# A change to a kernel

A Trainium2 kernel in raw Bass. Each change is traced through the code before it is run; then its result is given, and at the end why.

## The inputs

From the reference program:

~~~python
kernel_name = 'mk_flamingo_gated_d4_seqx_r8_8bc4fb'
~~~

The reference program's inputs, by name, type and shape:

~~~text
x: float32 [16, 128, 256]
ctx_2048: float32 [16, 128, 256]
g_xattn: float32 [4]
g_ffn: float32 [4]
L0_xattn_ssm_kernel: float32 [16, 256]
L0_xattn_D: float32 [16]
L0_ffn_router_w: float32 [64, 256]
L0_ffn_gate_up_proj: float32 [64, 128, 256]
L0_ffn_down_proj: float32 [64, 256, 64]
L0_ffn_shared_gate_w: float32 [64, 256]
L0_ffn_shared_up_w: float32 [64, 256]
L0_ffn_shared_down_w: float32 [256, 64]
L0_ffn_shared_expert_gate_w: float32 [1, 256]
L1_xattn_Wq: float32 [256, 256]
L1_xattn_Wk: float32 [256, 256]
L1_xattn_Wv: float32 [256, 256]
L1_ffn_router_w: float32 [256, 8]
L1_ffn_w1: float32 [8, 256, 1024]
L1_ffn_w2: float32 [8, 512, 256]
L1_ffn_w_gate: float32 [256, 1024]
L1_ffn_w_up: float32 [256, 1024]
L1_ffn_w_down: float32 [1024, 256]
L2_xattn_Wq: float32 [256, 256]
L2_xattn_bq: float32 [256]
L2_xattn_Wkv: float32 [256, 512]
L2_xattn_bkv: float32 [512]
L2_xattn_Wp: float32 [256, 256]
L2_xattn_bp: float32 [256]
L2_ffn_W1: float32 [1024, 256]
L2_ffn_b1: float32 [1024]
L2_ffn_W2: float32 [256, 1024]
L2_ffn_b2: float32 [256]
L2_ffn_s_act1: float32 [1]
L2_ffn_s_act2: float32 [1]
L3_ffn_w1: float32 [1024, 256]
L3_ffn_w2: float32 [256, 1024]
~~~

## The kernel

This version passes the check below. Parts that the changes do not touch are left out, as marked.

~~~python
from contextlib import ExitStack, contextmanager
import numpy as np
import concourse.bass as bass
from concourse import mybir
F32 = mybir.dt.float32
F16 = mybir.dt.float16
BF16 = mybir.dt.bfloat16
ALU = mybir.AluOpType
ACT = mybir.ActivationFunctionType
AXX = mybir.AxisListType.X
P = 128
NB = 16
D = 256
KT = D // P
T = NB * P
# ... lines 16 to 19 left out
    sh = Shared()
    def sb(n, shape, dt=F32):
        return ctx.enter_context(nc.sbuf_tensor(n, shape, dt))
    sh.X = sb("X", [P, NB, D])
    sh.H = sb("H", [P, NB, D])
    sh.gates = sb("gates", [P, 8])
    graw = sb("graw", [P, 8])
    sh.eps = sb("eps", [P, 1])
    sh.ident = sb("ident", [P, P])
    sh.ident16 = sb("ident16", [P, P], BF16)
    sh.identh = sb("identh", [P, P], F16)
# ... lines 31 to 35 left out
        def _(sp):
            sp.dma_start(sh.X[:, :, :], x.rearrange("b p d -> p b d")).then_inc(s_load, 16)
            sp.dma_start(graw[:, 0:4], g_xattn.partition_broadcast(P)).then_inc(s_load, 16)
            sp.dma_start(graw[:, 4:8], g_ffn.partition_broadcast(P)).then_inc(s_load, 16)
        @block.gpsimd
        def _(pool):
            nc.gpsimd.memset(sh.eps[:, :], EPS).then_inc(s_set, 1)
            nc.gpsimd.memset(sh.ident[:, :], 0.0).then_inc(s_set, 1)
            pool.wait_ge(s_set, 2)
            nc.gpsimd.affine_select(out=sh.ident[:, :], in_=sh.ident[:, :], compare_op=ALU.not_equal, fill=1.0,
                                    base=0, pattern=[[-1, P]], channel_multiplier=1).then_inc(s_ident, 1)
        @block.vector
        def _(dve):
            dve.wait_ge(s_ident, 1)
            nc.vector.tensor_copy(sh.ident16[:, :], sh.ident[:, :])
            nc.vector.tensor_copy(sh.identh[:, :], sh.ident[:, :])
    sh.graw = graw
# ... lines 53 to 59 left out
        self.nc, self.sh = nc, sh
# ... lines 61 to 78 left out
    def tile(self, t):
        self.nc.vector.tensor_scalar(self.sh.H[:, bass.ds(t, 1), :], self.sh.X[:, bass.ds(t, 1), :],
                                     self.mv[:, bass.ds(t, 1), 0], self.rstd[:, bass.ds(t, 1)],
                                     ALU.subtract, ALU.mult).then_inc(self.s_norm, 1)
# ... lines 83 to 95 left out
def long_convolution(nc, sh, ctx_flip, ctxT_flip, ssm_pad, ssm_D):
    NH, HD = 16, 8
# ... lines 98 to 103 left out
    with ExitStack() as ctx:
        def sb(n, shape, dt=F32):
            return ctx.enter_context(nc.sbuf_tensor("conv_" + n, shape, dt))
        def sem(n):
            return nc.alloc_semaphore(name="conv_" + n)
# ... lines 109 to 118 left out
        rows = nc.dram_tensor("conv_rows", [4, NB, P, D], F16, kind="Internal").ap()
        s_rows = sem("rows")
        gate = sh.gates[:, 0:1]
        S = ctx.enter_context(nc.psum_tensor("conv_S", [P, 2, HG, 512], F32))
# ... lines 123 to 128 left out
        s_S, s_A, s_Y, s_res = sem("S"), sem("A"), sem("Y"), sem("res")
        norm = Layernorm(nc, ctx, sh, "conv_ln")
        with nc.Block() as block:
# ... lines 132 to 151 left out
            def _(act):
                make_gates(nc, sh, act)
                norm.scalar(act)
                act.wait_ge(s_kf, 16)
                nc.scalar.activation(parts[:, 2, :, :], kf[:, :, :], ACT.Copy).then_inc(s_hi, 1)
                norm.whole(act)
                nc.scalar.activation(parts[:, 0, :, :], sh.H[:, :, :], ACT.Copy).then_inc(s_hi, 1)
# ... lines 159 to 216 left out
            def _(pe):
                pe.sem_inc(s_S, 2 * NG)
                pe.sem_inc(s_Y, 2 * NG)
                def scores(b, par, g):
                    k = b * NG + g
                    pe.wait_ge(s_A, k + 1)
                    for i in range(HG):
                        h = head(g, i)
                        nc.tensor.matmul(S[:, g % 2, i, 0:D], kst[:, par, h, 0:P], qst[:, par, h, :], start=True, stop=True)
                        last = nc.tensor.matmul(S[:, g % 2, i, D:W], kst[:, par, h, P:D], qst[:, par, h, P:D], start=True, stop=True)
                    last.then_inc(s_S, 1)
                def values(b, par, g):
                    pe.wait_ge(s_A, b * NG + g + 3)
                    for i in range(HG):
                        h = head(g, i)
                        rows = slice(h // CG * 32, h // CG * 32 + 32)
# ... lines 233 to 256 left out
def copy_indexed(nc, out, in_):
    return nc.vector.tensor_scalar(out, in_, 1.0, None, ALU.mult)
class Transposed:
    PAIRS = NB // 2
    def __init__(self, nc, ctx, sh, name, norm=None):
        self.nc, self.sh, self.norm = nc, sh, norm
# ... lines 263 to 265 left out
        self.TP = ctx.enter_context(nc.psum_tensor(name + "_TP", [P, 2, 2, 8 * P], F16))
# ... lines 267 to 277 left out
    def transposes(self, slot, par):
        return self.TP[:, slot, par, 0:2 * KT * P].rearrange("p (a k c) -> p a k c", a=2, k=KT)
    def vector(self, dve):
        nc, sh = self.nc, self.sh
# ... lines 282 to 297 left out
        nc, sh = self.nc, self.sh
# ... lines 299 to 335 left out
        def _(sp):
            for step in steps:
                step.sync(sp)
        @block.scalar
        def _(act):
            for step in steps:
                step.scalar(act)
        @block.vector
        def _(dve):
            for step in steps:
                step.vector(dve)
        @block.tensor
        def _(pe):
            for step in steps:
                step.tensor(pe)
# ... lines 351 to 353 left out
        self.experts, self.top, self.tiles, self.rows, self.chunk = experts, top, tiles, rows, chunk
# ... lines 355 to 360 left out
        self.nc, self.sh, self.m, self.w = nc, sh, m, w
# ... lines 362 to 364 left out
        sh.W = ctx.enter_context(nc.sbuf_tensor(name, [P, m.tiles + 2 * m.chunk, 2, TW], F16))
# ... lines 366 to 389 left out
    def tile(self, f):
        return self.sh.W[:, f + 2 * self.m.chunk, :, :].rearrange("p a c -> p (a c)").bitcast(F32)
LOW = -1.0e30
TAKEN = -3.0e38
def route(nc, sh, m, hT, load, router, weights_T, name):
# ... lines 395 to 397 left out
    with ExitStack() as ctx:
        def sb(n, shape, dt=F32):
            return ctx.enter_context(nc.sbuf_tensor(f"{name}_{n}", shape, dt))
        def sem(n):
            return nc.alloc_semaphore(name=f"{name}_{n}")
# ... lines 403 to 421 left out
        with nc.Block() as block:
            @block.sync
            def _(sp):
                sp.dma_start(rw[:, :, :], router).then_inc(s_load, 16)
                load.sync(sp)
                load.landed(sp)
                sp.wait_ge(s_ct, 1)
                sp.dma_start(weights_T, combT[:, :]).then_inc(s_out, 16)
                sp.wait_ge(s_out, 16)
# ... lines 431 to 462 left out
            def _(dve):
                done = [0]
# ... lines 465 to 501 left out
def experts(nc, sh, m, load, weights_T, gate, name):
    CT = 512
    NC = T // CT
    NF = m.tiles
    uses = ((NF + 1) // 2, NF // 2)
    with ExitStack() as ctx:
        def sb(n, shape, dt=F32):
            return ctx.enter_context(nc.sbuf_tensor(f"{name}_{n}", shape, dt))
# ... lines 510 to 519 left out
        O = ctx.enter_context(nc.psum_tensor(name + "_O", [P, CT // P, D], F32))
        s_wb, s_G, s_U, s_sg, s_t1, s_a, s_hi, s_lo, s_O = map(sems2, ("wb", "G", "U", "sg", "t1", "a", "hi", "lo", "O"))
        s_res = nc.alloc_semaphore(name=name + "_res")
# ... lines 523 to 541 left out
        with nc.Block() as block:
            @block.sync
            def _(sp):
                def step(c, f, u, n):
                    sp.wait_ge(s_t1[u], n + 1)
                    for half in range(2):
                        src = weights_T[bass.ds(f * 2 + half, 1), bass.ds(c * CT, CT)].to_broadcast([P // 2, CT])
                        sp.dma_start(wb[half * 64:half * 64 + 64, u, :], src).then_inc(s_wb[u], 16)
                with sp.Fori(0, NC) as c:
                    steps(sp, c, lambda f, u, n: step(c, f, u, n))
            @block.scalar
            def _(act):
                def step(f, u, n, split=None):
                    act.wait_ge(s_G[u], n + 1)
                    nc.scalar.activation(sg[:, u, :], G[:, u, :], ACT.Silu).then_inc(s_sg[u], 1)
                    if split:
                        split(f + READY)
                    act.wait_ge(s_a[u], n + 2)
                    act.wait_ge(s_O[u], n + 1)
                    nc.scalar.activation(ap[:, u, 0, :], a[:, u, :], ACT.Copy).then_inc(s_hi[u], 1)
# ... lines 562 to 570 left out
            def _(dve):
                def step(f, u, n, split=None):
# ... lines 573 to 591 left out
                def output(c):
                    u = (NF - 1) % 2
                    dve.wait_ge(s_O[u], (c + 1) * uses[u] + 1)
                    xs = sh.X[:, bass.ds(c * (CT // P), CT // P), :]
                    nc.vector.scalar_tensor_tensor(out=xs, in0=O[:, :, :], scalar=gate, in1=xs, op0=ALU.mult,
                                                   op1=ALU.add).then_inc(s_res, 1)
# ... lines 598 to 648 left out
class LoadSplit:
    def __init__(self, nc, ctx, items, name):
        self.nc, self.items = nc, items
        self.s_load = [nc.alloc_semaphore(name=f"{name}_load{i}") for i in range(len(items))]
        self.s_hi = nc.alloc_semaphore(name=name + "_hi")
        self.stages = [ctx.enter_context(nc.sbuf_tensor(f"{name}_stage{i}", [P, src.shape[1]], F32)) for i, (_, src) in enumerate(items)]
    def sync(self, sp):
        for s_load, stage, (_, src) in zip(self.s_load, self.stages, self.items):
            sp.dma_start(stage[:, :], src).then_inc(s_load, 16)
    def scalar(self, act):
        for s_load, stage, (dst, _) in zip(self.s_load, self.stages, self.items):
# ... lines 660 to 662 left out
        for i, (stage, (dst, _)) in enumerate(zip(self.stages, self.items)):
# ... lines 664 to 667 left out
def rms_attention(nc, sh, ctxT, weights, gate):
    NH, HD = 32, 8
    SLOT = 32
    GH = P // SLOT
    NG = NH // GH
    HE = HD + 1
    with ExitStack() as ctx:
        def sb(n, shape, dt=F32):
            return ctx.enter_context(nc.sbuf_tensor("rms_" + n, shape, dt))
        def sem(n):
            return nc.alloc_semaphore(name="rms_" + n)
# ... lines 679 to 683 left out
        with ExitStack() as inner:
# ... lines 685 to 690 left out
            sq = inner.enter_context(nc.sbuf_tensor("rms_sq", [P, 2, 2 * D], F32))
            QK = inner.enter_context(nc.psum_tensor("rms_QK", [P, 2, 2, D], F32))
            V = inner.enter_context(nc.psum_tensor("rms_V", [P, 2, 512], F32))
            s_mm, s_sq, s_ev, s_v, s_qk = map(sem, ("mm", "sq", "red", "v", "qk"))
            with nc.Block() as block:
# ... lines 696 to 723 left out
                def _(dve):
                    dve.sem_inc(s_ev, 2)
                    dve.sem_inc(s_qk, 2)
                    with dve.Fori(0, NB // 2) as pair:
                        for par in range(2):
# ... lines 729 to 732 left out
                            nc.vector.reduce_sum(ss[:, t, :], sq[:, par, :].rearrange("p (g d) -> p g d", d=HD),
                                                 axis=AXX).then_inc(s_ev, 1)
# ... lines 735 to 740 left out
        qT = sb("qT", [P, 2, NG, P], F16)
        kT = sb("kT", [P, 2, NG, P], F16)
        E = sb("E", [P, 4, 2, NG // 2, P])
# ... lines 744 to 751 left out
        S = ctx.enter_context(nc.psum_tensor("rms_S", [P, 2, 2, NG // 2, P], F32))
        O = ctx.enter_context(nc.psum_tensor("rms_O", [P, 2, 512], F32))
        s_hi, s_lo, s_TQ, s_TK, s_qT, s_kT, s_S, s_E, s_El, s_vh, s_vl, s_O, s_osum, s_inv, s_on, s_res = map(sem, (
# ... lines 755 to 761 left out
        with nc.Block() as block:
            @block.gpsimd
            def _(pool):
                nc.gpsimd.memset(lift[:, :], float(np.log(1024.0)))
                nc.gpsimd.memset(eps6[:, :], 1e-6).then_inc(s_eps, 1)
                nc.gpsimd.memset(qs[:, :, :, :], 0.0).then_inc(s_zero, 1)
                nc.gpsimd.memset(ks[:, :, :, :], 0.0).then_inc(s_zero, 1)
                nc.gpsimd.memset(vx[:, :, :, 0, HD:HE], 1.0)
                nc.gpsimd.memset(vx[:, :, :, 1, HD:HE], 0.0)
                pool.wait_ge(s_vh, 1)
                nc.gpsimd.tensor_tensor(vx[:, :, :, 1, 0:HD], vf[:, :, :, :], vx[:, :, :, 0, 0:HD], ALU.subtract).then_inc(s_vl, 1)
            @block.tensor
            def _(pe):
# ... lines 775 to 777 left out
                def transposes(t, par):
                    pe.wait_ge(s_lo, t + 1)
                    for side, st, out, read, done in ((0, qs, TQ, s_qT, s_TQ), (1, ks, TK, s_kT, s_TK)):
                        pe.wait_ge(read, t + 1)
                        for g in range(NG):
                            last = nc.tensor.transpose(out[:, g, :], st[:, par, g * GH:(g + 1) * GH, :].rearrange("p h s -> p (h s)"), sh.identh[:, :])
                        last.then_inc(done, 1)
                def scores(t, par, r):
# ... lines 786 to 796 left out
                def values(t, par, r):
# ... lines 798 to 809 left out
                def tile(t, par, ahead):
                    for r in range(NR):
                        if r + 2 < NR:
                            scores(t, par, r + 2)
                        elif ahead >= 1:
                            scores(t + 1, 1 - par, r + 2 - NR)
                        if r == 1 and ahead >= 1:
                            transposes(t + 1, 1 - par)
                        values(t, par, r)
# ... lines 819 to 840 left out
                def tile(t, par, ahead):
                    for r in range(2, NR):
                        exponentials(t, r)
                    if ahead >= 1:
                        queries(t + 1, 1 - par)
                        exponentials(t + 1, 0)
                        exponentials(t + 1, 1)
# ... lines 848 to 852 left out
            def _(dve):
# ... lines 854 to 872 left out
                def output(t, par):
# ... lines 874 to 877 left out
                    nc.vector.tensor_tensor(osum[:, :, :].rearrange("p (b h) d -> p b h d", b=2), o[:, :, :, HE:2 * HE],
                                            osum[:, :, :].rearrange("p (b h) d -> p b h d", b=2), ALU.add).then_inc(s_osum, 1)
# ... lines 880 to 885 left out
                    nc.vector.scalar_tensor_tensor(out=sh.X[:, t, :], in0=on[:, par, :, :].rearrange("p h d -> p (h d)"),
                                                   scalar=gate, in1=sh.X[:, t, :], op0=ALU.mult, op1=ALU.add).then_inc(s_res, 1)
                def keys(t, par):
                    dve.wait_ge(s_TK, t + 3)
                    dve.wait_ge(s_S, t * NR + NR)
                    nc.vector.tensor_copy(kT[:, par, :, :], TK[:, :, :]).then_inc(s_kT, 1)
                def low(t, r):
                    dve.wait_ge(s_E, t * NR + r + 3)
# ... lines 894 to 916 left out
class TokensTransposed:
    def __init__(self, nc, ctx, sh, name, ints, ready):
        self.nc, self.sh, self.ints, self.ready = nc, sh, ints, ready
        self.s_T, self.s_read = (nc.alloc_semaphore(name=f"{name}_{n}") for n in ("T", "read"))
        self.TP = ctx.enter_context(nc.psum_tensor(name + "_TP", [P, 2, 4, P], F32))
    def scalar(self, act):
        act.sem_inc(self.s_read, 2)
        with act.Fori(0, NB // 4) as four:
            for i in range(4):
                t = four * 4 + i
                act.wait_ge(self.s_T, t + 1)
                self.nc.scalar.activation(self.sh.hT[:, 0, :, bass.ds(t * P, P)], self.TP[:, i % 2, 0:KT, :], ACT.Copy).then_inc(self.s_read, 1)
# ... lines 929 to 938 left out
def quantised_attention(nc, sh, a, gate):
    NH, HD = 16, 16
    SLOT = 2 * HD
    GH = P // SLOT
    NG = NH // GH
    HALF = T // 2
    KB = HALF // P
    LN255 = float(np.log(255.0))
    with ExitStack() as ctx:
        def sb(n, shape, dt=F32, where=ctx):
            return where.enter_context(nc.sbuf_tensor("qa_" + n, shape, dt))
        def sem(n):
            return nc.alloc_semaphore(name="qa_" + n)
        qT = sb("qT", [P, NG, T], F16)
        kT = sb("kT", [P, NG, T], F16)
        V = sb("V", [P, NB, D], BF16)
        neg_sq = sb("neg_sq", [P, NB, NH])
        sq = sb("sq", [P, NB, NH])
        svb = sb("svb", [P, D])
        bias = sb("bias", [P, 3, D])
        bv = sb("bv", [P, KT])
        wp = sb("wp", [P, 2, KT * D], F16)
        with ExitStack() as inner:
# ... lines 962 to 967 left out
            Y = sb("Y", [P, NB, D], F32, inner)
# ... lines 969 to 974 left out
            s_b, s_b4, s_mmk, s_mmq, s_mmv, s_evk, s_evq, s_evv, s_c, s_st, s_st1, s_st2, s_vi, s_Tk, s_Tq, s_Tv, s_tk, s_tq, s_tv, s_sv, s_out, s_in = map(sem, (
# ... lines 976 to 983 left out
            with nc.Block() as block:
                @block.sync
                def _(sp):
                    for i, x in enumerate(("bq", "bk", "bp")):
                        sp.dma_start(bias[:, i, :], a["qa_" + x].partition_broadcast(P)).then_inc(s_b, 16)
# ... lines 989 to 995 left out
                def _(pool):
                    pool.wait_ge(s_b4, 2)
                    nc.gpsimd.tensor_tensor(sh.X[:, :, :], sh.X[:, :, :], bias[:, 2, :].unsqueeze(1).to_broadcast([P, NB, D]), ALU.add)
                @block.tensor
                def _(pe):
# ... lines 1001 to 1012 left out
                    def transposes(groups, source, ident, s_T, s_t):
                        with pe.Fori(0, NB // 4) as four:
                            for i4 in range(4):
                                t, par = four * 4 + i4, i4 % 2
                                pe.wait_ge(s_t, t + 1)
                                for g in range(groups):
                                    last = nc.tensor.matmul(TR[:, par, g, :], source(g, t), ident, start=True, stop=True)
                                last.then_inc(s_T, 1)
                    project(lambda part, k, t: cT[:, part, bass.ds(t * P + k * T, P)], wk, s_evk, s_mmk)
                    for m in range(KT):
                        for c in range(4):
# ... lines 1024 to 1027 left out
                            for wpart, xpart in PRODUCTS:
                                for k in range(KT):
                                    last = nc.tensor.matmul(VP[:, n % 2, :], wv[:, wpart, k * D + m * P:k * D + (m + 1) * P],
                                                            cT[:, xpart, k * T + c * 512:k * T + (c + 1) * 512],
# ... lines 1032 to 1035 left out
                    project(lambda part, k, t: sh.hT[:, part, k, bass.ds(t * P, P)], wq, s_evq, s_mmq)
# ... lines 1037 to 1040 left out
                    transposes(KT, lambda m, t: ints[:, m, bass.ds(t * P, P)], sh.ident16[:, :], s_Tv, s_tv)
# ... lines 1042 to 1045 left out
                def _(act):
                    def transposed(groups, target, s_T, s_t):
                        with act.Fori(0, NB // 4) as four:
                            for i4 in range(4):
                                t, par = four * 4 + i4, i4 % 2
                                act.wait_ge(s_T, t + 1)
                                nc.scalar.activation(target(t), TR[:, par, 0:groups, :], ACT.Copy).then_inc(s_t, 1)
# ... lines 1053 to 1055 left out
                    for m in range(KT):
                        for c in range(4):
                            n = m * 4 + c
                            act.wait_ge(s_mmv, n + 1)
                            nc.scalar.activation(vT[:, m, c * 512:(c + 1) * 512], VP[:, n % 2, :], ACT.Identity,
                                                 bias=bv[:, m:m + 1]).then_inc(s_evv, 1)
                    transposed(NG, lambda t: kT[:, :, bass.ds(t * P, P)], s_Tk, s_tk)
                    transposed(KT, lambda t: V[:, t, :].rearrange("p (m c) -> p m c", m=KT), s_Tv, s_tv)
                    act.wait_ge(s_st1, 1)
                    nc.scalar.activation(stack[:, :, :, HD:SLOT].rearrange("p t h s -> p (t h) s"),
                                         stack[:, :, :, 0:HD].rearrange("p t h s -> p (t h) s"), ACT.Copy).then_inc(s_st2, 1)
                    transposed(NG, lambda t: qT[:, :, bass.ds(t * P, P)], s_Tq, s_tq)
                @block.vector
                def _(dve):
# ... lines 1070 to 1074 left out
                    inv = neg_sq[:, :, :].rearrange("p t h -> p (t h)")
                    def evacuate(s_mm, s_ev, out):
                        with dve.Fori(0, NB // 4) as four:
# ... lines 1078 to 1082 left out
                    def integers(scale):
                        flat = scale[:, :, :].rearrange("p t h -> p (t h)")
                        chained(nc.vector.tensor_reduce(out=flat, in_=y, axis=AXX, op=ALU.max, apply_absolute_value=True))
# ... lines 1086 to 1088 left out
                        chained(nc.vector.tensor_scalar(Z[:, :, :], Z[:, :, :], MAGIC, MAGIC, ALU.add, ALU.subtract))
# ... lines 1090 to 1093 left out
                    nc.vector.tensor_scalar_mul(bias[:, 0, :], bias[:, 0, :], float(HD) ** -0.5).then_inc(s_b4, 1)
                    nc.vector.tensor_scalar(bias[:, 2, :], bias[:, 2, :], gate, None, ALU.mult).then_inc(s_b4, 1)
                    dve.wait_ge(s_b4, 1)
                    evacuate(s_mmk, s_evk, lambda t, psum: nc.vector.tensor_tensor(Y[:, t, :], psum, bias[:, 1, :], ALU.add))
                    flat = integers(amax)
                    chained(nc.vector.tensor_scalar(Z[:, :, :], Z[:, :, :], 127.0, -127.0, ALU.min, ALU.max))
                    chained(nc.vector.tensor_tensor(y, z, flat.unsqueeze(2).to_broadcast(wide), ALU.mult))
                    chained(nc.vector.tensor_copy(st[:, :, 0:HD], y))
                    nc.vector.tensor_tensor(st[:, :, HD:SLOT], y, st[:, :, 0:HD], ALU.subtract).then_inc(s_st, 1)
                    dve.wait_ge(s_st, 1)
                    evacuate(s_mmq, s_evq, lambda t, psum: nc.vector.scalar_tensor_tensor(
                        out=Y[:, t, :], in0=psum, scalar=float(HD) ** -0.5, in1=bias[:, 0, :], op0=ALU.mult, op1=ALU.add))
                    dve.wait_ge(s_evv, 4 * KT)
                    chained(nc.vector.tensor_reduce(out=sv[:, :], in_=vT, axis=AXX, op=ALU.max, apply_absolute_value=True))
                    nc.vector.tensor_scalar(sv[:, :], sv[:, :], 1.0 / 127.0, 1e-8, ALU.mult, ALU.max).then_inc(s_sv, 1)
                    dve.wait_ge(s_sv, 1)
                    chained(nc.vector.reciprocal(rsv[:, :], sv[:, :]))
                    for m in range(KT):
                        last = nc.vector.tensor_scalar(zT[:, m, :], vT[:, m, :], rsv[:, m:m + 1], MAGIC, ALU.mult, ALU.add)
                    chained(last)
                    chained(nc.vector.tensor_scalar(zT, zT, MAGIC, 127.0, ALU.subtract, ALU.min))
                    nc.vector.tensor_scalar(ints[:, :, :], zT, -127.0, None, ALU.max).then_inc(s_vi, 1)
                    dve.wait_ge(s_vi, 1)
                    integers(sq)
# ... lines 1118 to 1266 stand in the diff
            run(nc, transposed, OutProjection(nc, tail, sh, transposed, wp, gate))
class ScaledOutputs:
    def __init__(self, nc, ctx, sh, sums, value_scales, heads):
        self.nc, self.sh, self.sums, self.value_scales, self.heads = nc, sh, sums, value_scales, heads
        self.s_sum, self.s_inv, self.s_norm = (nc.alloc_semaphore(name=f"qa_scaled_{x}") for x in ("sum", "inv", "norm"))
        self.s_head = nc.alloc_semaphore(name="qa_scaled_head")
        self.inv = ctx.enter_context(nc.sbuf_tensor("qa_inv", [P, NB, heads], F32))
        self.tot = ctx.enter_context(nc.sbuf_tensor("qa_tot", [P, NB * heads], F32))
    def statistics(self, dve):
        nc = self.nc
        nc.vector.tensor_tensor(self.tot[:, :], self.sums[:, :, 0], self.sums[:, :, 1], ALU.add).then_inc(self.s_sum, 1)
        dve.wait_ge(self.s_sum, 1)
        nc.vector.reciprocal(self.inv[:, :, :].rearrange("p t h -> p (t h)"), self.tot[:, :]).then_inc(self.s_inv, 1)
        dve.wait_ge(self.s_inv, 1)
    def pair(self, dve, p):
        nc, sh = self.nc, self.sh
        for t in (p * 2, p * 2 + 1):
            h = sh.H[:, t, :].rearrange("p (h d) -> p h d", h=self.heads)
            nc.vector.tensor_tensor(h, h, self.inv[:, t, :].unsqueeze(2).to_broadcast([P, self.heads, D // self.heads]),
                                    ALU.mult).then_inc(self.s_head, 1)
        for i in range(2):
            t = p * 2 + i
            dve.wait_ge(self.s_head, t + 1)
            h = sh.H[:, t, :].rearrange("q (m p) -> q m p", m=KT)
# ... lines 1291 to 1293 left out
class OutProjection:
    def __init__(self, nc, ctx, sh, transposed, w, gate):
        self.nc, self.sh, self.transposed, self.w, self.gate = nc, sh, transposed, w, gate
        self.s_mm, self.s_ev = (nc.alloc_semaphore(name=f"qa_out_{x}") for x in ("mm", "ev"))
        self.Q = ctx.enter_context(nc.psum_tensor("qa_out", [P, 2, 512], F32))
# ... lines 1299 to 1302 left out
    def vector(self, dve):
        nc, sh = self.nc, self.sh
        dve.sem_inc(self.s_ev, 2)
        with dve.Fori(0, NB // 4) as four:
            for i in range(4):
                t = four * 4 + i
                dve.wait_ge(self.s_mm, t + 1)
                nc.vector.scalar_tensor_tensor(out=sh.X[:, t, :], in0=self.Q[:, i % 2, 0:D], scalar=self.gate, in1=sh.X[:, t, :],
                                               op0=ALU.mult, op1=ALU.add).then_inc(self.s_ev, 1)
    def tensor(self, pe):
        nc = self.nc
        self.transposed.whole(pe)
        with pe.Fori(0, NB // 4) as four:
            for j in range(4):
# ... lines 1317 to 1319 left out
                for a, b in PRODUCTS:
                    for k in range(KT):
                        last = nc.tensor.matmul(self.Q[:, j % 2, 0:D], self.sh.hT[:, a, k, bass.ds(t * P, P)],
# ... lines 1323 to 1325 left out
def chain_on(eng, s, start=0):
    done = [start]
    def chained(ins):
        done[0] += 1
        ins.then_inc(s, 1)
        eng.wait_ge(s, done[0])
    return chained
def quantised_ffn(nc, sh, a, gate):
    F = 1024
    NF = F // P
    CT = 512
    with ExitStack() as ctx:
        def sb(n, shape, dt=F32, where=ctx):
            return where.enter_context(nc.sbuf_tensor("qf_" + n, shape, dt))
        def sem(n):
            return nc.alloc_semaphore(name="qf_" + n)
# ... lines 1342 to 1351 left out
        with ExitStack() as inner:
# ... lines 1353 to 1357 left out
            s_load, s_am, s_amx, s_c, s_b2 = map(sem, ("load", "am", "amx", "chain", "b2"))
            norm = Layernorm(nc, inner, sh, "qf_ln")
            s_ints = sem("ints")
            turned = TokensTransposed(nc, inner, sh, "qf_T", ints, s_ints)
            with nc.Block() as block:
                @block.tensor
                def _(pe):
                    turned.tensor(pe)
                @block.sync
                def _(sp):
                    sp.dma_start(f1[:, :], a["qf_w1"]).then_inc(s_load, 16)
                    sp.dma_start(f2[:, :], a["qf_w2"]).then_inc(s_load, 16)
                    sp.dma_start(b1[:, :], a["qf_b1"]).then_inc(s_load, 16)
                    sp.dma_start(b2[:, :], a["qf_b2"].partition_broadcast(P)).then_inc(s_load, 16)
                    sp.dma_start(sa[:, 0:1], a["qf_s1"].partition_broadcast(P)).then_inc(s_load, 16)
                    sp.dma_start(sa[:, 1:2], a["qf_s2"].partition_broadcast(P)).then_inc(s_load, 16)
                @block.gpsimd
                def _(pool):
                    pool.wait_ge(s_am, 2)
                    nc.gpsimd.partition_all_reduce(amx[:, :], am[:, :], P, bass.bass_isa.ReduceOp.max).then_inc(s_amx, 1)
                    pool.wait_ge(s_b2, 1)
                    nc.gpsimd.tensor_tensor(sh.X[:, :, :], sh.X[:, :, :], b2[:, :].unsqueeze(1).to_broadcast([P, NB, D]), ALU.add)
                @block.scalar
                def _(act):
                    norm.scalar(act)
                    turned.scalar(act)
# ... lines 1384 to 1419 left out
        O = ctx.enter_context(nc.psum_tensor("qf_O", [P, 2, 2, D], F32))
        s_H, s_r, s_z, s_hq, s_O, s_res = map(sem, ("H", "r", "z", "hq", "O", "res"))
        with nc.Block() as block:
# ... lines 1423 to 1447 left out
            def _(act):
                act.sem_inc(s_r, 2)
                with act.Fori(0, T // CT // 2) as pair:
                    for par in range(2):
                        ch = pair * 2 + par
                        for f in range(NF):
# ... lines 1454 to 1456 left out
                            nc.scalar.activation(r[:, f % 2, :], Hp[:, f % 2, :], ACT.Relu, bias=b1[:, f:f + 1], scale=c[:, 4:5]).then_inc(s_r, 1)
            @block.vector
            def _(dve):
                dve.sem_inc(s_z, 2)
                dve.sem_inc(s_res, 2)
                def outputs(ch):
                    for bank in range(2):
                        dve.wait_ge(s_O, 2 * ch + bank + 5)
                        xs = sh.X[:, bass.ds(ch * NT + bank * 2, 2), :]
                        nc.vector.scalar_tensor_tensor(out=xs, in0=O[:, bank, :, :], scalar=c[:, 5:6], in1=xs, op0=ALU.mult,
                                                       op1=ALU.add).then_inc(s_res, 1)
                with dve.Fori(0, T // CT // 2) as pair:
                    for par in range(2):
                        ch = pair * 2 + par
                        dve.wait_ge(s_O, 2 * ch + 2)
                        for f in range(NF):
                            n = ch * NF + f
                            dve.wait_ge(s_r, n + 3)
                            nc.vector.tensor_scalar(z[:, f % 2, :], r[:, f % 2, :], 15.0, MAGIC, ALU.min, ALU.add).then_inc(s_z, 1)
# ... lines 1476 to 1478 left out
def causal_attention(nc, sh, a, gate):
    NH, HD = 16, 16
    SLOT = 64
    NG = NH // 2
    HE = HD + 1
    SCALE = float(HD) ** -0.5
    LIFT = float(np.log(4096.0))
    with ExitStack() as ctx:
        def sb(n, shape, dt=F32):
            return ctx.enter_context(nc.sbuf_tensor("ca_" + n, shape, dt))
        def sem(n):
            return nc.alloc_semaphore(name="ca_" + n)
# ... lines 1491 to 1497 left out
        qT = sb("qT", [P, 2, NG, P], F16)
        kT = sb("kT", [P, 2, NG, P], F16)
# ... lines 1500 to 1502 left out
        E = sb("E", [P, 2, 8, P])
        eT = sb("eT", [P, 2, 2, 8, P], F16)
        inv = sb("inv", [P, NH])
        on = sb("on", [P, NH, HD])
        S = ctx.enter_context(nc.psum_tensor("ca_S", [P, 2, 2, 4, P], F32))
        TQ = ctx.enter_context(nc.psum_tensor("ca_TQ", [P, NG, P], F16))
        ET = ctx.enter_context(nc.psum_tensor("ca_ET", [P, 8, P], F32))
        O = ctx.enter_context(nc.psum_tensor("ca_O", [P, 512], F32))
        s_load, s_set, s_set1, s_mask, s_vx, s_qlo, s_klo, s_hi, s_khi, s_T, s_tr, s_S, s_m, s_d, s_E, s_ET, s_eh, s_el, s_V, s_inv, s_on, s_res = map(sem, (
# ... lines 1512 to 1519 left out
        with nc.Block() as block:
            @block.sync
            def _(sp):
                sp.dma_start(cx[:, :, :], a["ctx"].rearrange("b p d -> p b d")).then_inc(s_load, 16)
# ... lines 1524 to 1544 left out
            def _(pe):
# ... lines 1546 to 1551 left out
                def scores(t, par, r):
# ... lines 1553 to 1556 left out
                    for i in range(4):
                        for j in range(2):
                            rows = slice(j * SLOT, (j + 1) * SLOT)
# ... lines 1560 to 1562 left out
                def transposes(t, par, side):
                    stack, ready = ((qs, s_qlo), (ks, s_klo))[side]
                    pe.wait_ge(ready, t + 1)
                    pe.wait_ge(s_tr, 2 * t + side + 1)
                    for g in range(NG):
                        last = nc.tensor.transpose(TQ[:, g, :], stack[:, par, 2 * g:2 * g + 2, :].rearrange("p h s -> p (h s)"), sh.identh[:, :])
                    last.then_inc(s_T, 1)
# ... lines 1570 to 1576 left out
                def values(t, r):
# ... lines 1578 to 1608 left out
            def _(act):
# ... lines 1610 to 1622 left out
                def exponentials(t, r):
# ... lines 1624 to 1626 left out
                    nc.scalar.activation(E[:, r, :, :], d[:, r, :, :, :].rearrange("p a b c -> p (a b) c"), ACT.Exp,
                                         bias=lift[:, 0:1], scale=SCALE).then_inc(s_E, 1)
# ... lines 1629 to 1647 left out
            def _(dve):
# ... lines 1649 to 1669 left out
                def output(t):
# ... lines 1671 to 1701 left out
def ternary_ffn(nc, sh, a, gate, out):
    F = 1024
    NF = F // P
    with ExitStack() as ctx:
        def sb(n, shape, dt=F32, where=ctx):
            return where.enter_context(nc.sbuf_tensor("tf_" + n, shape, dt))
        def sem(n):
            return nc.alloc_semaphore(name="tf_" + n)
# ... lines 1710 to 1734 left out
                def _(sp):
                    sp.dma_start(f1[:, :, :].rearrange("p k n -> p (k n)"), a["tf_w1"]).then_inc(s_load, 16)
                    sp.dma_start(f2[:, :, :].rearrange("p k n -> p (k n)"), a["tf_w2"]).then_inc(s_load, 16)
                @block.scalar
                def _(act):
                    norm.scalar(act)
                    act.wait_ge(s_load, 32)
                    nc.scalar.activation(ab[:, :], f1[:, :, :].rearrange("p k n -> p (k n)"), ACT.Abs).then_inc(s_abs, 1)
                    nc.scalar.activation(ab2[:, :], f2[:, :, :].rearrange("p k n -> p (k n)"), ACT.Abs).then_inc(s_abs, 1)
                    turned.scalar(act)
# ... lines 1745 to 1787 left out
        TP = ctx.enter_context(nc.psum_tensor("tf_TP", [P, 2, NF, P], F16))
        O = ctx.enter_context(nc.psum_tensor("tf_O", [P, 2, 512], F32))
        s_H, s_h, s_g, s_c, s_gi, s_T, s_gT, s_O, s_tmp, s_res = map(sem, ("H", "h", "g", "chain2", "gi", "T", "gT", "O", "tmp", "res"))
# ... lines 1791 to 1798 left out
            def _(sp):
                with sp.Fori(0, NB // 4) as four:
                    sp.wait_ge(s_res, four * 4 + 4 + 2)
                    sp.dma_start(out[bass.ds(four * 4, 4), :, :].rearrange("b p d -> p b d"), sh.X[:, bass.ds(four * 4, 4), :]).then_inc(s_out, 16)
                sp.wait_ge(s_out, 16 * (NB // 4))
# ... lines 1804 to 1892 left out
    before = nc.snapshot_sems()
# ... lines 1894 to 1898 left out
        sh = make_shared(nc, ctx, a["x"], a["g_xattn"], a["g_ffn"])
        with own_semaphores(nc):
            long_convolution(nc, sh, a["ctx_flip"], a["ctxT_flip"], a["ssm_pad"], a["ssm_D"])
        sh.hT = ctx.enter_context(nc.sbuf_tensor("hT", [P, 2, KT, T], F16))
# ... lines 1903 to 1931 left out
    return np.concatenate(cols, axis=2).reshape(P, F * TW)
def expert_layouts(n):
    gu = n["L0_ffn_gate_up_proj"]
    I = gu.shape[1] // 2
# ... lines 1936 to 1986 left out
~~~

## The check

Each version is built for the chip and then run in the instruction-level simulator with its race detector on. The run must end, and the outputs must be finite and agree with the reference within bounds. A version can fail by a data race, a semaphore race, a deadlock, NaN or inf, wrong values, a read of memory that it has not written, or a refusal by the build. The simulator fills memory that was never written with NaN and refuses most reads of bytes that still belong to an earlier tile.

## Change 1, to the kernel above

~~~diff
--- before.py
+++ after.py
@@ -1118,149 +1118,113 @@
                     dve.wait_ge(s_Tk, NB)
                     nc.vector.tensor_scalar(st[:, :, 0:HD], z, 127.0, -127.0, ALU.min, ALU.max).then_inc(s_st1, 1)
                     nc.vector.tensor_scalar_mul(neg_sq[:, :, :], sq[:, :, :], -1.0)
+        units = NB * NH
+        RING = 3
+        LAG = 5
         qb = sb("qb", [P, 2, GH, NG // 2, P], F16)
-        mx = sb("mx", [P, 2, 3])
+        mx = sb("mx", [P, 2, 2])
         mm = sb("mm", [P, 2])
         nb = sb("nb", [P, 2])
-        ln255 = sb("ln255", [P, 1])
         sums = sb("sums", [P, NB * NH, 2])
-        e16 = sb("e16", [P, 2, 2, HALF], mybir.dt.uint16)
-        pb = sb("pb", [P, 4, 2, KB, P], BF16)
-        pT = sb("pT", [P, 2, 2, KB, P], BF16)
-        s_qz, s_q, s_Sa, s_Sb, s_Ea, s_Eb, s_mx, s_mm2, s_nb, s_cast, s_Ta, s_Tb, s_eva, s_evb, s_V, s_o = map(sem, (
-            "qz", "q", "Sa", "Sb", "Ea", "Eb", "mx", "mm2", "nb", "cast", "Ta", "Tb", "eva", "evb", "V", "o"))
+        e16 = sb("e16", [P, RING, T], mybir.dt.uint16)
+        eT = sb("eT", [P, RING, NB, P], mybir.dt.uint16)
+        pT = sb("pT", [P, RING, NB, P], BF16)
+        s_qz, s_q, s_S, s_E, s_mx, s_mm2, s_nb, s_cast, s_V, s_o = map(sem, (
+            "qz", "q", "S", "E", "mx", "mm2", "nb", "cast", "V", "o"))
+        s_X = [sem(f"X{i}") for i in range(RING)]
         with ExitStack() as pctx:
-            Sa = pctx.enter_context(nc.psum_tensor("qa_Sa", [P, 2, HALF], F32))
-            Sb = pctx.enter_context(nc.psum_tensor("qa_Sb", [P, HALF], F32))
-            TP = pctx.enter_context(nc.psum_tensor("qa_TP", [P, KB, P], BF16))
+            S = pctx.enter_context(nc.psum_tensor("qa_S", [P, 3, HALF], F32))
             O = pctx.enter_context(nc.psum_tensor("qa_O", [P, NH * HD], F32))
-            LAG = 5
-            def skewed(eng, step):
-                units = NB * NH
-                for i in range(LAG):
-                    step(i, lambda lag, i=i: 0 if i >= lag else None)
-                with eng.Fori(0, NB - 1) as t:
-                    for i in range(LAG, LAG + NH):
-                        step(i % NH, lambda lag, i=i, t=t: t + 1 if i - lag >= NH else t)
-                for i in range(LAG + (NB - 1) * NH, units + LAG):
-                    step(i % NH, lambda lag, i=i: (i - lag) // NH if i - lag < units else None)
             with nc.Block() as block:
+                @block.sync
+                def _(sp):
+                    for u in range(units):
+                        sp.wait_ge(s_E, 2 * u + 2)
+                        if u >= RING:
+                            sp.wait_ge(s_cast, u - RING + 1)
+                        sp.dma_start_transpose(eT[:, u % RING, :, :], e16[:, u % RING, :]).then_inc(s_X[u % RING], 16)
                 @block.gpsimd
                 def _(pool):
-                    nc.gpsimd.memset(ln255[:, :], LN255).then_inc(s_qz, 1)
                     nc.gpsimd.memset(qb[:, :, :, :, :], 0.0).then_inc(s_qz, 1)
-                    pool.wait_ge(s_qz, 2)
-                    with pool.Fori(0, NB) as t:
+                    pool.wait_ge(s_qz, 1)
+                    for t in range(NB):
                         for half in range(2):
-                            pool.wait_ge(s_Sb, 2 * t * NH + (half + 1) * NH)
+                            if t >= 1:
+                                pool.wait_ge(s_S, 2 * ((t - 1) * NH + (half + 1) * NH // 2))
                             for j in range(GH):
                                 rows = slice(j * SLOT, (j + 1) * SLOT)
-                                last = nc.gpsimd.tensor_copy(qb[rows, half, j, :, :], qT[rows, half * 2:half * 2 + 2, bass.ds(t * P, P)])
-                            last.then_inc(s_q, 1)
+                                nc.gpsimd.tensor_copy(qb[rows, half, j, :, :],
+                                                      qT[rows, half * 2:half * 2 + 2, t * P:(t + 1) * P]).then_inc(s_q, 1)
                 @block.tensor
                 def _(pe):
-                    pe.sem_inc(s_Sb, 2 * NH)
-                    def scores(h, out, first, done):
+                    def scores(u):
+                        t, h = divmod(u, NH)
                         g, j = h // GH, h % GH
-                        for c in range(0, HALF, 512):
-                            last = nc.tensor.matmul(out[:, c:c + 512], qb[:, g // 2, j, g % 2, :],
-                                                    kT[:, g, first + c:first + c + 512], start=True, stop=True)
-                            if first or c + 512 == HALF:
-                                last.then_inc(done, 1)
-                    def transposes(h, half):
-                        for b in range(KB):
-                            last = nc.tensor.transpose(TP[:, b, :], pb[:, h % 4, half, b, :], sh.ident16[:, :])
-                        return last
-                    def step(i, tile):
-                        if (t := tile(1)) is not None:
-                            h = (i - 1) % NH
-                            pe.wait_ge(s_Eb, t * NH + h + 1)
-                            scores(h, Sb, HALF, s_Sb)
-                        if (t := tile(4)) is not None:
-                            h = (i - 4) % NH
-                            pe.wait_ge(s_cast, t * NH + h + 3)
-                            pe.wait_ge(s_evb, t * NH + h + 1)
-                            transposes(h, 0).then_inc(s_Ta, 1)
-                        if (t := tile(0)) is not None:
-                            h = i
-                            if h % 8 == 0:
-                                pe.wait_ge(s_q, 2 * t + 1 + h // 8)
-                            pe.wait_ge(s_Ea, t * NH + h + 1)
-                            scores(h, Sa[:, h % 2, :], 0, s_Sa)
-                        if (t := tile(5)) is not None:
-                            h = (i - 5) % NH
-                            pe.wait_ge(s_eva, t * NH + h + 1)
-                            pe.wait_ge(s_evb, t * NH + h + 2)
-                            if h == 0:
-                                pe.wait_ge(s_o, t + 1)
-                            for b in range(2 * KB):
-                                last = nc.tensor.matmul(O[:, h * HD:(h + 1) * HD], pT[:, h % 2, b // KB, b % KB, :],
-                                                        V[:, b, h * HD:(h + 1) * HD], start=b == 0, stop=b == 2 * KB - 1)
-                            last.then_inc(s_V, 1)
-                        if (t := tile(4)) is not None:
-                            h = (i - 4) % NH
-                            pe.wait_ge(s_eva, t * NH + h + 1)
-                            transposes(h, 1).then_inc(s_Tb, 1)
-                    pe.sem_inc(s_V, 2)
-                    pe.sem_inc(s_Tb, 4)
-                    skewed(pe, step)
+                        if h % 8 == 0:
+                            pe.wait_ge(s_q, t * 2 * GH + (h // 8 + 1) * GH)
+                        for half in range(2):
+                            n = 2 * u + half
+                            if n >= 3:
+                                pe.wait_ge(s_E, n - 2)
+                            for c in range(0, HALF, 512):
+                                last = nc.tensor.matmul(S[:, n % 3, c:c + 512], qb[:, g // 2, j, g % 2, :],
+                                                        kT[:, g, half * HALF + c:half * HALF + c + 512], start=True, stop=True)
+                            last.then_inc(s_S, 1)
+                    def values(u):
+                        t, h = divmod(u, NH)
+                        pe.wait_ge(s_cast, u + 1)
+                        if h == 0 and t >= 1:
+                            pe.wait_ge(s_o, t)
+                        for b in range(NB):
+                            last = nc.tensor.matmul(O[:, h * HD:(h + 1) * HD], pT[:, u % RING, b, :],
+                                                    V[:, b, h * HD:(h + 1) * HD], start=b == 0, stop=b == NB - 1)
+                        last.then_inc(s_V, 1)
+                    for i in range(units + LAG):
+                        if i < units:
+                            scores(i)
+                        if i >= LAG:
+                            values(i - LAG)
                 @block.scalar
                 def _(act):
-                    act.sem_inc(s_Ea, 2)
-                    act.sem_inc(s_Eb, 1)
-                    act.wait_ge(s_qz, 2)
-                    def exponential(t, h, half, scores):
-                        return nc.scalar.activation(e16[:, h % 2, half, :], scores, ACT.Exp, bias=nb[:, h % 2:h % 2 + 1],
-                                                    scale=sq[:, t, h:h + 1], accum_out=sums[:, t * NH + h, half:half + 1])
-                    def step(i, tile):
-                        if (t := tile(1)) is not None:
-                            h = (i - 1) % NH
-                            act.wait_ge(s_mm2, t * NH + h + 1)
-                            nc.scalar.activation(nb[:, h % 2:h % 2 + 1], mm[:, h % 2:h % 2 + 1], ACT.Identity, bias=ln255[:, 0:1],
-                                                 scale=neg_sq[:, t, h:h + 1]).then_inc(s_nb, 1)
-                            act.wait_ge(s_nb, t * NH + h + 1)
-                            act.wait_ge(s_cast, t * NH + h + 1)
-                            exponential(t, h, 1, Sb[:, :]).then_inc(s_Eb, 1)
-                            exponential(t, h, 0, Sa[:, h % 2, :]).then_inc(s_Ea, 1)
-                        if (t := tile(3)) is not None:
-                            h = (i - 3) % NH
-                            act.wait_ge(s_Ta, t * NH + h + 1)
-                            act.wait_ge(s_V, t * NH + h + 1)
-                            nc.scalar.activation(pT[:, h % 2, 0, :, :], TP[:, :, :], ACT.Copy).then_inc(s_eva, 1)
-                    skewed(act, step)
+                    for u in range(units):
+                        t, h = divmod(u, NH)
+                        act.wait_ge(s_nb, u + 1)
+                        if u >= RING:
+                            act.wait_ge(s_X[u % RING], 16 * (u // RING))
+                        for half in range(2):
+                            n = 2 * u + half
+                            nc.scalar.activation(e16[:, u % RING, half * HALF:(half + 1) * HALF], S[:, n % 3, :], ACT.Exp,
+                                                 bias=nb[:, u % 2:u % 2 + 1], scale=sq[:, t, h:h + 1],
+                                                 accum_out=sums[:, u, half:half + 1]).then_inc(s_E, 1)
                 @block.vector
                 def _(dve):
-                    dve.sem_inc(s_cast, 2)
-                    dve.sem_inc(s_evb, 1)
-                    dve.sem_inc(s_o, 1)
-                    def step(i, tile):
-                        if (t := tile(1)) is not None:
-                            h = (i - 1) % NH
-                            u = t * NH + h
-                            for q in range(2):
-                                dve.wait_ge(s_Sb, 2 * u + q + 1 + 2 * NH)
-                                nc.vector.reduce_max(mx[:, h % 2, q + 1:q + 2], Sb[:, q * 512:(q + 1) * 512], axis=AXX).then_inc(s_mx, 1)
-                            dve.wait_ge(s_mx, 3 * u + 3)
-                            nc.vector.tensor_scalar(mm[:, h % 2:h % 2 + 1], mx[:, h % 2, 0:1], mx[:, h % 2, 1:2], mx[:, h % 2, 2:3],
-                                                    ALU.max, ALU.max).then_inc(s_mm2, 1)
-                        if (t := tile(0)) is not None:
-                            h = i
-                            dve.wait_ge(s_Sa, t * NH + h + 1)
-                            nc.vector.reduce_max(mx[:, h % 2, 0:1], Sa[:, h % 2, :], axis=AXX).then_inc(s_mx, 1)
-                        if (t := tile(4)) is not None:
-                            h = (i - 4) % NH
-                            dve.wait_ge(s_Tb, t * NH + h + 5)
-                            dve.wait_ge(s_V, t * NH + h + 1)
-                            nc.vector.tensor_copy(pT[:, h % 2, 1, :, :], TP[:, :, :]).then_inc(s_evb, 1)
-                        if (t := tile(2)) is not None:
-                            h = (i - 2) % NH
-                            dve.wait_ge(s_Ea, t * NH + h + 3)
-                            dve.wait_ge(s_Tb, t * NH + h + 1)
-                            nc.vector.tensor_copy(pb[:, h % 4, :, :, :], e16[:, h % 2, :, :]).then_inc(s_cast, 1)
-                        if (i - 5) % NH == NH - 1 and (t := tile(5)) is not None:
-                            dve.wait_ge(s_V, t * NH + NH + 2)
-                            copy_indexed(nc, sh.H[:, t, :], O[:, :]).then_inc(s_o, 1)
-                    skewed(dve, step)
+                    def maxima(u):
+                        t, h = divmod(u, NH)
+                        i = u % 2
+                        for half in range(2):
+                            n = 2 * u + half
+                            dve.wait_ge(s_S, n + 1)
+                            nc.vector.reduce_max(mx[:, i, half:half + 1], S[:, n % 3, :], axis=AXX).then_inc(s_mx, 1)
+                        dve.wait_ge(s_mx, 2 * u + 2)
+                        nc.vector.tensor_scalar(mm[:, i:i + 1], mx[:, i, 0:1], mx[:, i, 1:2], neg_sq[:, t, h:h + 1],
+                                                ALU.max, ALU.mult).then_inc(s_mm2, 1)
+                        dve.wait_ge(s_mm2, u + 1)
+                        nc.vector.tensor_scalar(nb[:, i:i + 1], mm[:, i:i + 1], LN255, None, ALU.add).then_inc(s_nb, 1)
+                    def cast(u):
+                        dve.wait_ge(s_X[u % RING], 16 * (u // RING + 1))
+                        if u >= RING:
+                            dve.wait_ge(s_V, u - RING + 1)
+                        nc.vector.tensor_copy(pT[:, u % RING, :, :], eT[:, u % RING, :, :]).then_inc(s_cast, 1)
+                    def output(t):
+                        dve.wait_ge(s_V, t * NH + NH)
+                        nc.vector.tensor_copy(sh.H[:, t, :], O[:, :]).then_inc(s_o, 1)
+                    for i in range(units + LAG + 1):
+                        if i > LAG and (i - LAG) % NH == 0:
+                            output((i - LAG) // NH - 1)
+                        if i < units:
+                            maxima(i)
+                        if LAG - 2 <= i < units + LAG - 2:
+                            cast(i - LAG + 2)
         with ExitStack() as tail:
             scaled = ScaledOutputs(nc, tail, sh, sums, svb, NH)
             transposed = Transposed(nc, tail, sh, "qa_oT", scaled)
~~~

### Trace

1. Hunks in order.
 - Constants: `RING = 3`, `LAG = 5`, `units = 256`.
 - Buffers: `mx` becomes [P,2,2], `ln255` and `pb` go, `e16` becomes [P,3,2048] uint16, `eT` is new, `pT` becomes [P,3,16,128] bf16.
 - Semaphores: 10 named plus `s_X[0..2]`, against 16 before.
 - PSUM: `S` [P,3,1024] F32 replaces `Sa`, `Sb` and `TP`; `O` stays.
 - Sync: new DMA transposes from `e16` to `eT`.
 - Pool: the `qb` refill is unrolled, with one `s_q` increment per copy.
 - PE: `scores(u)` and `values(u - 5)`; the PE transposes are gone.
 - ACT: only the two exponentials per unit.
 - DVE: `maxima`, `cast`, `output`.

2. Space. `S` is 3·1024·4 = 12 KiB, six banks; `O` is 1 KiB, one bank. Seven of eight banks are used, and each 512-column matmul stays in one bank. In SBUF the old `e16`, `pb`, `pT` took 8+16+8 = 32 KiB; the new `e16`, `eT`, `pT` take 12+12+12 = 36 KiB. The 4 KiB growth comes after `inner`, with its 16 KiB `Y` and others, is released. The full total cannot be formed from the printed lines.

3. `qb` fill. GH = 4 and NG = 4, so a tile gives 8 increments of `s_q`. PE at h = 0 waits for 8t+4, at h = 8 for 8t+8. For t = 0 that is 4 and 8, for t = 7 it is 60 and 64, for t = 15 it is 124 and 128, the final total. Could a half-1 copy supply one of the first four counts? The copies are issued in order on one queue that the Trainium skill's TensorE page describes as FIFO per Q7, and by its GPSIMD page an instruction completes only when all eight cores are done. Each core reaches the half-1 copies after its share of all half-0 copies, so counts 1 to 4 belong to half 0.

4. `qb` refill. Pool at t = 1, half 0 waits for `s_S` ≥ 2·8 = 16, the end of heads 0 to 7; half 1 waits for 32. At t = 15 the values are 464 and 480. Head h reads `qb[:, g // 2]`, and g // 2 = h // 8, so the halves agree. Matmuls complete in program order, so the last matmul's increment covers the earlier reads. The memset precedes the copies through `pool.wait_ge(s_qz, 1)`. The copies start at partitions 0, 32, 64, 96 and touch no PSUM.

5. `S` ring. n = 0, 1, 2 need no wait, with slots 0, 1, 2. n = 3 waits for `s_E` ≥ 1, the exponential of n = 0. n = 511 waits for 509, which is n = 508 in the same slot 511 % 3 = 1. Can the overwrite pass the DVE maximum? The exponential of n waits for `s_nb` ≥ u+1, and `nb` follows both maxima through `s_mx` and `s_mm2`. The same chain orders the PE write before ACT's read, since DVE waited for `s_S` ≥ n+1. No two engines share a bank unordered.

6. Small double buffers. `maxima(u)` overwrites `nb[:, u % 2]`, which exponentials of u-2 read. It first waits for `s_S` ≥ 2u+1, and PE wrote n = 2u only after `s_E` ≥ 2u-2, both exponentials of u-2. For u = 2 that is `s_E` ≥ 2. The `mx` and `mm` slots are read before `s_nb` of u-2, so they are covered too. Same-engine reads wait on `s_mx` ≥ 2u+2 and `s_mm2` ≥ u+1, so nothing stale is read. `s_mx` ends at 512.

7. Arithmetic. `ALU.max, ALU.mult` gives max(mx0, mx1)·`neg_sq`; both pointer scalars are F32 [P,1], as the Trainium skill's VectorE page asks for matching dtypes. Adding `LN255` gives the old bias. DVE now reads `neg_sq`, written by DVE without an increment in the preceding block; the block end and the opening `s_S` wait lie between. The read is of that name and shape.

8. `e16` and transposes. Sync at u waits for `s_E` ≥ 2u+2, both halves written. ACT at u = 3 waits for `s_X[0]` ≥ 16, transpose 0 landed; at u = 130 it waits for `s_X[1]` ≥ 688, which is 43 transposes (1, 4, ..., 127); at u = 255 for `s_X[0]` ≥ 1360, 85 transposes (0 to 252). Could two DMAs share one semaphore in flight? Transpose u follows `s_E` 2u+2, which follows ACT's wait for transpose u-3, so no.

9. `eT` and `pT`. Sync at u = 3 waits for `s_cast` ≥ 1, cast(0) done reading slot 0. DVE cast(u) waits for `s_X[u % 3]` ≥ 16·(u//3+1): 16 at u = 0, 1376 at u = 255, which has 86 transposes in slot 0. cast(3) waits for `s_V` ≥ 1 before replacing `pT` slot 0; PE reads it only after `s_cast` ≥ u+1. All three rings close.

10. Transpose legality. The input row is 2048 two-byte elements over 128 partitions, issued from Sync, destination SBUF. Slot starts are multiples of 4096 bytes within each tensor. The only transposing stream is Sync's, so the two-stream corruption does not arise. Output [P,16,128] matches sixteen 128×128 blocks with the key in the partition, as `V[:, b, ...]` needs. The Trainium skill's DMA page names bf16 and fp16 as the two-byte types; `uint16` has the same size and the move carries bits only. It does not say how the builder judges uint16 or the three-dimensional destination. This stays the open risk.

11. Cast. `eT` uint16 to `pT` bf16 is a numeric conversion, as `e16` to `pb` was; integers up to 255 are exact in bf16. The order of cast and transpose does not change values.

12. Deadlock. In DVE iteration i = u+3, `maxima(u+3)` precedes `cast(u)`. It needs `scores(u+3)`, which PE issues after `values(u-3)`, which needs cast(u-3), done at iteration u. Those scores need `s_E` ≥ 2u+5, unit u+2, whose ACT wait is transpose u-1; Sync there needs cast(u-4). All lie earlier. Then cast(u) needs `values(u-3)` and transpose u, also free. At the start u = 0 to 2 has no ring waits on `e16`, `eT` or `pT`; in the tail, i from 256 to 260, only casts 253 to 255 and values 251 to 255 remain.

13. `O`. output(0) stands at i = 21 and waits for `s_V` ≥ 16; values(15) is in PE's iteration 20. values(16), iteration 21, waits for `s_o` ≥ 1. output(15) stands at i = 261, inside range(262), waiting for 256. PE cannot write the bank while DVE reads it. Each head group starts with `b == 0` and finishes before the next group opens, so clearing the written bits harms nothing.

14. Weighing. No race, cycle, stale read or changed formula was found. The riskiest access is the DMA write of `eT`, closed by `sp.wait_ge(s_cast, u - RING + 1)` on one side and `dve.wait_ge(s_X[u % RING], 16 * (u // RING + 1))` on the other. A refusal of the uint16 or blocked transpose is the remaining doubt. The forecast is a pass.

Verdict before the run: it passes the check (chance of passing: 77 in 100).

### Result

The version passed the check. It also gave the right result on a Trainium2 chip.

## Why change 1 passed

A near version failed with a data race:

~~~text
PsumBankConflict: PSUM bank conflict (core 0): DVE READ(qa_O) and the earlier PE WRITE(qa_O) both use PSUM bank 6, partitions 0-31, and nothing orders them: the earlier instruction is PE instruction #11368 and engine DVE is only synchronized with PE instructions through #11352.
Prior Instruction I-9308 :  PE Matmult out=[dt.float32@qa_O_set+256:[[512, 128], [1, 16]]] in=[dt.bfloat16@qa_V_set+3840:[[4096, 128], [1, 16]], dt.bfloat16@qa_pT_set+3968:[[6144, 128], [1, 128]]] start_tensor_calc=False stop_tensor_calc=True tile_size=(128, 128) tile_position=(0, 0)  update:S[qa_V]++1
[cut]
~~~

From that version to this one:

~~~diff
--- before.py
+++ after.py
@@ -1135,5 +1135,5 @@
         with ExitStack() as pctx:
             S = pctx.enter_context(nc.psum_tensor("qa_S", [P, 3, HALF], F32))
-            O = pctx.enter_context(nc.psum_tensor("qa_O", [P, 2, NH * HD], F32))
+            O = pctx.enter_context(nc.psum_tensor("qa_O", [P, NH * HD], F32))
             with nc.Block() as block:
                 @block.sync
@@ -1174,8 +1174,8 @@
                         t, h = divmod(u, NH)
                         pe.wait_ge(s_cast, u + 1)
-                        if h == 0 and t >= 2:
-                            pe.wait_ge(s_o, t - 1)
+                        if h == 0 and t >= 1:
+                            pe.wait_ge(s_o, t)
                         for b in range(NB):
-                            last = nc.tensor.matmul(O[:, t % 2, h * HD:(h + 1) * HD], pT[:, u % RING, b, :],
+                            last = nc.tensor.matmul(O[:, h * HD:(h + 1) * HD], pT[:, u % RING, b, :],
                                                     V[:, b, h * HD:(h + 1) * HD], start=b == 0, stop=b == NB - 1)
                         last.then_inc(s_V, 1)
@@ -1218,12 +1218,12 @@
                     def output(t):
                         dve.wait_ge(s_V, t * NH + NH)
-                        nc.vector.tensor_copy(sh.H[:, t, :], O[:, t % 2, :]).then_inc(s_o, 1)
+                        nc.vector.tensor_copy(sh.H[:, t, :], O[:, :]).then_inc(s_o, 1)
                     for i in range(units + LAG + 1):
+                        if i > LAG and (i - LAG) % NH == 0:
+                            output((i - LAG) // NH - 1)
                         if i < units:
                             maxima(i)
                         if LAG - 2 <= i < units + LAG - 2:
                             cast(i - LAG + 2)
-                        if i > LAG and (i - LAG) % NH == 0:
-                            output((i - LAG) // NH - 1)
         with ExitStack() as tail:
             scaled = ScaledOutputs(nc, tail, sh, sums, svb, NH)
~~~

The easiest place to break is `O`, which PE writes and DVE reads. In the near version `O` was `[P, 2, NH * HD]` F32, 2·256·4 = 2 KiB, so both slots filled one PSUM bank. PE waited only for `s_o` ≥ t-1 from t = 2 on, so `values` of tile t+1 could write slot (t+1) % 2 while DVE copied slot t % 2. The columns differ, but the bank and partitions are the same.

The message fits. The PE write at `qa_O_set+256` is head 0 of slot 1, and nothing orders the DVE read against it. DVE is synchronised with PE only through #11352, sixteen instructions before #11368. That is likely the last `scores` matmul, awaited by `maxima`, with the sixteen `values` matmuls after it. The DVE instruction is not printed; the copy in `output` of an even tile is likely.

The rule, stated by the message and the PSUM page, is that two engines must be ordered per bank and quadrant, not per address. Here `if h == 0 and t >= 1:` with `pe.wait_ge(s_o, t)` keeps PE off the bank until tile t-1 is copied, and `dve.wait_ge(s_V, t * NH + NH)` holds the copy until all sixteen heads are written.

The trace in hindsight. The forecast was right. Step 13 decided it: output(0) and values(16) both fall in iteration 21, with `s_V` ≥ 16 one way and `s_o` ≥ 1 the other; recounted, both hold. Steps 5, 6, 8, 9 and 12 also recount correctly. 

Step 14 ranked the `eT` write as the riskiest access, while the near version broke at `O`, which step 13 had closed.

The result settles two doubts: the build takes a `uint16` transpose with the blocked destination `eT` (step 10), and the SBUF total that step 2 could not form fits. Step 7 rested partly on the end of the preceding block ordering `neg_sq`, which is builder behaviour, not a printed line.

To carry over. When a PSUM accumulator is given two slots or reduced to one, compute its bytes per bank: slots that share a 2 KiB bank and a quadrant need the writer's writes to be ordered against the other engine's read of either slot, as if there were one.
